# A change to a kernel

A Trainium2 kernel in raw Bass. Each change is traced through the code before it is run; then its result is given, and at the end why.

## The inputs

From the reference program:

~~~python
kernel_name = 'mk_early_fusion_d4_tok_img1024_r4_2449fb'
~~~

The reference program's inputs, by name, type and shape:

~~~text
x: float32 [4, 3, 96, 96]
txt: float32 [4, 512, 256]
L0_tok_W: float32 [256, 768]
L0_tok_b: float32 [256]
L0_tok_cls_token: float32 [1, 1, 256]
L0_tok_pos_embedding: float32 [1, 37, 256]
L0_attn_W_qkv: float32 [3072, 256]
L0_attn_W_out: float32 [256, 512]
L0_ffn_weight: float32 [256, 256]
L0_ffn_bias: float32 [256]
L1_attn_w_qkv: float32 [256, 768]
L1_attn_b_qkv: float32 [768]
L1_attn_w_out: float32 [256, 256]
L1_attn_b_out: float32 [256]
L1_ffn_w_gate: float32 [1024, 256]
L1_ffn_w_up: float32 [1024, 256]
L1_ffn_w_down: float32 [256, 1024]
L2_attn_Wq: float32 [256, 256]
L2_attn_bq: float32 [256]
L2_attn_Wk: float32 [256, 256]
L2_attn_bk: float32 [256]
L2_attn_Wv: float32 [256, 256]
L2_attn_bv: float32 [256]
L2_attn_Wo: float32 [256, 256]
L2_attn_bo: float32 [256]
L2_ffn_w_gate: float32 [704, 256]
L2_ffn_w_up: float32 [704, 256]
L2_ffn_w_down: float32 [256, 704]
L3_attn_log_A_real: float32 [64]
L3_attn_log_A_imag: float32 [64]
L3_attn_B_w: float32 [128, 256]
L3_attn_C_w: float32 [256, 128]
L3_attn_D_w: float32 [256, 256]
L3_ffn_shared_up: float32 [1024, 256]
L3_ffn_shared_gate: float32 [1024, 256]
L3_ffn_shared_down: float32 [256, 1024]
L3_ffn_routed_up: float32 [7, 1024, 256]
L3_ffn_routed_gate: float32 [7, 1024, 256]
L3_ffn_routed_down: float32 [7, 256, 1024]
L3_ffn_router_w: float32 [7, 256]
~~~

## The kernel

This version passes the check below. Parts that the changes do not touch are left out, as marked.

~~~python
from contextlib import ExitStack
import concourse.bass as bass
from concourse import mybir
F32 = mybir.dt.float32
BF16 = mybir.dt.bfloat16
I32 = mybir.dt.int32
ALU = mybir.AluOpType
ACT = mybir.ActivationFunctionType
AX = mybir.AxisListType
B = 4
D = 256
KD = D // 128
# ... lines 13 to 15 left out
TP = 110
NJ = 5
SP = TP * NJ
NT = B * NJ
# ... lines 20 to 28 left out
        sb = lambda name, shape, dt=F32: ctx.enter_context(nc.sbuf_tensor(name, shape, dt))
# ... lines 30 to 42 left out
def stage_tokens(k):
# ... lines 44 to 46 left out
    with ExitStack() as ctx:
        sb = lambda name, shape, dt=F32: ctx.enter_context(nc.sbuf_tensor(name, shape, dt))
        sem = lambda name: k.semaphore(name)
# ... lines 50 to 54 left out
        ps = ctx.enter_context(nc.psum_tensor("tok_ps", [NP, B, BANK], F32))
# ... lines 56 to 101 left out
def emit_layernorm(k, dve, base, ln, b, tiles, ready=None):
    nc = k.nc
    n = 0
    def link(ins):
        nonlocal n
        n += 1
        ins.then_inc(ln.chain, 1)
        dve.wait_ge(ln.chain, base * LN_LINKS + n)
    for j in range(tiles):
        last = nc.vector.bn_stats(ln.stats[:, j], k.h[0:TP, b * tiles + j])
    link(last)
    me, se, mo, so = (ln.stats[:, :, i] for i in (1, 2, 4, 5))
    diff, mean, dev, var, rstd, half = (ln.small[:, i, 0:tiles] for i in range(6))
    nc.vector.tensor_tensor(diff, me, mo, ALU.subtract)
# ... lines 116 to 126 left out
    for j in range(tiles if ready is not None else 0):
        nc.vector.tensor_scalar(ln.xn[:, j], k.h[0:TP, b * tiles + j], mean[:, j:j + 1], rstd[:, j:j + 1],
                                ALU.subtract, ALU.mult).then_inc(ready, 1)
# ... lines 130 to 132 left out
class LayerNorm:
    def __init__(self, sb, sem, tiles, kept=None):
        self.stats = sb("ln_stats", [TP, tiles, 6])
        self.small = sb("ln_small", [TP, 6, tiles])
        self.xn = sb("ln_xn", [TP, kept or tiles, D])
        self.chain = sem("ln_chain")
def stage_attention0(k):
# ... lines 140 to 146 left out
    with ExitStack() as ctx:
        sb = lambda name, shape, dt=F32: ctx.enter_context(nc.sbuf_tensor("a0_" + name, shape, dt))
        sem = lambda name: k.semaphore("a0_" + name)
# ... lines 150 to 154 left out
        ln = LayerNorm(sb, sem, NJ)
# ... lines 156 to 175 left out
        ps = ctx.enter_context(nc.psum_tensor("a0_ps", [128, 8, BANK], F32))
# ... lines 177 to 189 left out
        pv_mm, o_norm, ct_ps, ct_done, out_mm, h_done = (
            sem(n) for n in ("pv_mm", "o_norm", "ct_ps", "ct_done", "out_mm", "h_done"))
# ... lines 192 to 247 left out
        def _(act):
# ... lines 249 to 254 left out
            with act.Fori(0, B) as b:
# ... lines 256 to 316 left out
                for j in range(NJ):
                    act.wait_ge(ct_ps, b * NJ + j + 1)
                    act.wait_ge(out_mm, b * NJ + j + 1)
# ... lines 320 to 338 left out
        def _(dve):
# ... lines 340 to 342 left out
            dve.sem_inc(h_done, 2)
            for w in range(NW):
                dve.wait_ge(w_hi, w + 1)
                nc.vector.scalar_tensor_tensor(wlo[:, :, w * INNER:(w + 1) * INNER], wstage[:],
                                               SCALE if w in (3, 4) else 1.0,
                                               whi[:, :, w * INNER:(w + 1) * INNER], ALU.mult, ALU.subtract
                                               ).then_inc(w_lo, 1)
            with dve.Fori(0, B) as b:
                emit_layernorm(k, dve, b, ln, b, NJ, xn_ready)
                dve.wait_ge(x_hi, b + 1)
                nc.vector.tensor_tensor(xlo[:, :, 0:4 * TP], ps[:, 0:4:2, 0:4 * TP], xhi[:, :, 0:4 * TP], ALU.subtract)
                nc.vector.tensor_tensor(xlo[:, :, 4 * TP:SP], ps[:, 1:4:2, 0:TP], xhi[:, :, 4 * TP:SP], ALU.subtract
                                        ).then_inc(x_lo, 1)
                with dve.Fori(0, NW) as w:
                    for u in range(4):
                        dve.wait_ge(proj_hi, (b * NW + w) * 4 + u + 1 + CREDIT)
                        q = 4 + u % 2 * 2
                        nc.vector.tensor_tensor(stg[:, u, 1].rearrange("p (a c) -> p a c", a=2),
                                                ps[:, q:q + 2, 0:HALF],
                                                stg[:, u, 0].rearrange("p (a c) -> p a c", a=2), ALU.subtract
# ... lines 363 to 368 left out
                def second(head, u, hp, step):
# ... lines 370 to 392 left out
                    if 0 <= step - 3 < NJ:
# ... lines 394 to 397 left out
                        nc.vector.tensor_scalar(ctxo[:, i, bass.ds(head * DH, DH)],
# ... lines 399 to 401 left out
                for j in range(NJ):
                    dve.wait_ge(out_mm, b * NJ + j + 1 + 2)
                    nc.vector.tensor_tensor(k.h[0:TP, b * NJ + j], k.h[0:TP, b * NJ + j], ps[0:TP, 2 + j % 2, 0:D],
                                            ALU.add).then_inc(h_done, 1)
        @block.tensor
        def _(pe):
            pe.sem_inc(tr_mm, 2)
            pe.sem_inc(pv_mm, 2)
            pe.sem_inc(out_mm, 2)
            pe.wait_ge(w_lo, NW)
            pe.wait_ge(wout_in, 32)
            with pe.Fori(0, B) as b:
                for j in range(NJ):
                    pe.wait_ge(xn_ready, b * NJ + j + 1)
                    for c in range(2):
                        q, col = (2 * c, j * TP) if j < 4 else (2 * c + 1, 0)
                        ins = nc.tensor.transpose(ps[:, q, col:col + TP], ln.xn[:, j, c * 128:(c + 1) * 128],
                                                  k.ident[0:TP, 0:TP])
                    ins.then_inc(xT_ps, 1)
                with pe.Fori(0, NW) as w:
                    pe.wait_ge(x_lo, b + 1)
                    for u in range(4):
# ... lines 424 to 426 left out
                        for c in range(2):
                            wh = whi[:, c, bass.ds(w * INNER + u * 128, 128)]
                            wl = wlo[:, c, bass.ds(w * INNER + u * 128, 128)]
# ... lines 430 to 445 left out
                def first(head, u, hp, j):
                    n = b * HEADS + head
                    ku, vu, qu, qc = mixed[u][:, 0], mixed[u][:, 1], double[u][:, 0], double[u][:, 1]
                    if j == 0:
                        pe.wait_ge(landed[u], (b * HP + hp + 1) * 96)
                        if isinstance(head, int) and head == 0:
# ... lines 452 to 476 left out
                def second(head, u, hp, step):
# ... lines 478 to 521 left out
                    if 0 <= step - 3 < NJ:
# ... lines 523 to 525 left out
                        for j in range(i + 1):
                            ins = nc.tensor.matmul(ps[0:TP, 7, 0:DH],
                                                   pT[:, i % 2, j], v[:, j, bass.ds(head * DH, DH)],
# ... lines 529 to 532 left out
                for j in range(NJ + 1):
# ... lines 534 to 540 left out
                    if j >= 1:
                        i = j - 1
                        pe.wait_ge(ct_done, b * NJ + i + 1)
                        pe.wait_ge(h_done, b * NJ + i + 1)
# ... lines 545 to 547 left out
                        ins.then_inc(out_mm, 1)
ROUND = 1.5 * 2.0 ** 23
def stage_ffn0(k):
# ... lines 551 to 553 left out
    with ExitStack() as ctx:
        sb = lambda n, shape, dt=F32: ctx.enter_context(nc.sbuf_tensor("f0_" + n, shape, dt))
        sem = lambda n: k.semaphore("f0_" + n)
        ln = LayerNorm(sb, sem, NT)
# ... lines 558 to 577 left out
        ps = ctx.enter_context(nc.psum_tensor("f0_ps", [128, 4, BANK], F32))
        w_in, w_abs, w_mean, link, x_max, x_all, scales = (
            sem(n) for n in ("w_in", "w_abs", "w_mean", "link", "x_max", "x_all", "scales"))
        shifted, quantised, transposed, xq_done, out_mm, scaled, h_done = (
            sem(n) for n in ("shifted", "quantised", "transposed", "xq_done", "out_mm", "scaled", "h_done"))
# ... lines 583 to 588 left out
        def _(pool):
            pool.wait_ge(w_abs, 1)
            nc.gpsimd.partition_all_reduce(wall[:], wsum[:], 128, bass.bass_isa.ReduceOp.add).then_inc(w_mean, 1)
            for i in range(2):
                pool.wait_ge(x_max, i + 1)
                nc.gpsimd.partition_all_reduce(xall[:, i:i + 1], xmax[:, i:i + 1], TP, bass.bass_isa.ReduceOp.max
                                               ).then_inc(x_all, 1)
        @block.vector
        def _(dve):
# ... lines 598 to 607 left out
            emit_layernorm(k, dve, 0, ln, 0, NT)
            TS, TT, STT = nc.vector.tensor_scalar, nc.vector.tensor_tensor, nc.vector.scalar_tensor_tensor
            mean, var, rstd = (ln.small[:, i] for i in (1, 3, 4))
            (dmax, sa, sb_, ah, al, bh, bl, pa, ra, p1, e1, p2, e2, res, pm, lowm, eq, g0, pg, eg, rg, pc, ec,
             scale) = (fine[:, i] for i in range(24))
            for j in range(NT):
                last = TS(ln.xn[:, j], k.h[0:TP, j], mean[:, j:j + 1], None, ALU.subtract)
            chained(last)
            chained(nc.vector.tensor_reduce(dmax, ln.xn[:], AX.X, ALU.max, apply_absolute_value=True))
            def split(a, t, high, low):
                chained(STT(t, a, 4097.0, a, ALU.mult, ALU.subtract))
                chained(STT(high, a, 4097.0, t, ALU.mult, ALU.subtract))
                chained(TT(low, a, high, ALU.subtract))
            def product(a, b, p, e):
# ... lines 622 to 625 left out
                chained(TT(ra, pa, p, ALU.subtract))
# ... lines 627 to 632 left out
            chained(TT(res, res, e2, ALU.subtract))
            chained(TT(e1, e1, var, ALU.mult))
            chained(TT(res, res, e1, ALU.subtract))
# ... lines 636 to 651 left out
            chained(nc.vector.scalar_tensor_tensor(wq[:], w[:], thr[:, 0:1], wneg[:], ALU.is_gt, ALU.subtract))
# ... lines 653 to 661 left out
            chained(TT(pg, pg, eg, ALU.subtract))
            chained(TS(eg, g0, xall[:, 1:2], None, ALU.mult))
            chained(TT(pg, pg, eg, ALU.subtract))
# ... lines 665 to 670 left out
            for g in range(NG + 1):
                if g < NG:
                    u = g % 2
                    for tile in range(GROUP):
                        j = g * GROUP + tile
                        ins = TS(t[:, u, tile * D:(tile + 1) * D], ln.xn[:, j], inv[:, j:j + 1], ROUND,
# ... lines 677 to 681 left out
                    nc.vector.tensor_scalar(q[:, u].rearrange("p t c -> p (t c)"), t[:, u], ROUND, None, ALU.subtract
                                            ).then_inc(quantised, 1)
                if g >= 1:
                    i = g - 1
                    u = i % 2
                    dve.wait_ge(out_mm, i + 1)
# ... lines 688 to 698 left out
                    ins.then_inc(h_done, 1)
        @block.scalar
        def _(act):
            for g in range(NG):
                act.wait_ge(transposed, g + 1)
                if g >= 2:
                    act.wait_ge(out_mm, g - 1)
# ... lines 706 to 708 left out
        def _(pe):
            for g in range(NG + 1):
                if g < NG:
                    pe.wait_ge(quantised, g + 1)
# ... lines 713 to 720 left out
                if g >= 1:
# ... lines 722 to 730 left out
                    ins.then_inc(out_mm, 1)
# ... lines 732 to 758 left out
def ahead(head, n):
    return not isinstance(head, int) or 0 <= head + n < 16
def stage_attention16(k, name, rope, causal):
# ... lines 762 to 768 left out
    with ExitStack() as ctx:
        sb = lambda n, shape, dt=F32: ctx.enter_context(nc.sbuf_tensor(f"{name}_{n}", shape, dt))
        sem = lambda n: k.semaphore(f"{name}_{n}")
        ln = LayerNorm(sb, sem, NT, NJ)
# ... lines 773 to 798 left out
        ps = ctx.enter_context(nc.psum_tensor(name + "_ps", [128, 8, BANK], F32))
# ... lines 800 to 810 left out
        v_set, ctx_in, ctx_norm, out_mm, h_done = (
            sem(n) for n in ("v_set", "ctx_in", "ctx_norm", "out_mm", "h_done"))
# ... lines 813 to 849 left out
        def _(pool):
# ... lines 851 to 855 left out
            with pool.Fori(0, B) as b:
                for m in range(4 + 1):
                    if m < 4:
                        pool.wait_ge(high, b * 4 + m + 1)
                        nc.gpsimd.tensor_tensor(rest[:, m % 2], feat[:, m % 2], stg[:, m % 2, 0], ALU.subtract
                                                ).then_inc(rested, 1)
                    if m >= 1:
                        i = m - 1
                        pool.wait_ge(middle, b * 4 + i + 1)
                        nc.gpsimd.tensor_tensor(stg[:, i % 2, 2], rest[:, i % 2], stg[:, i % 2, 1], ALU.subtract
                                                ).then_inc(low, 1)
        @block.scalar
        def _(act):
# ... lines 869 to 886 left out
            def batch(b):
                def rows(head):
                    act.wait_ge(m_mm, b * HEADS + head + 1)
                    slot = bass.ds(head, 1)
# ... lines 891 to 893 left out
                def step(head, u, pair):
# ... lines 895 to 905 left out
                    if isinstance(head, int) and head == HH:
                        restack(0)
                def take(pair):
                    n = b * HEADS + pair * 2
                    act.wait_ge(pv_mm, n + 2 + 2)
                    nc.scalar.copy(pairs[:, bass.ds(pair, 1)].rearrange("p o (a c) -> p (o a) c", a=2),
# ... lines 912 to 924 left out
        def _(dve):
            dve.sem_inc(h_done, 2)
# ... lines 927 to 935 left out
            emit_layernorm(k, dve, 0, ln, 0, NT)
            mean, rstd = ln.small[:, 1], ln.small[:, 4]
            with dve.Fori(0, B) as b:
                for j in range(NJ):
                    t = b * NJ + j
                    nc.vector.tensor_scalar(ln.xn[:, j], k.h[0:TP, t], mean[:, bass.ds(t, 1)], rstd[:, bass.ds(t, 1)],
                                            ALU.subtract, ALU.mult).then_inc(xn_ready, 1)
# ... lines 943 to 962 left out
            def batch(b):
# ... lines 964 to 970 left out
                def split(head, u):
# ... lines 972 to 975 left out
                    nc.vector.tensor_tensor(nr[:, u], nm[:, u], m3[:, u, :, 0], ALU.subtract).then_inc(m_link, 1)
# ... lines 977 to 979 left out
                    nc.vector.tensor_tensor(m3[:, u, :, 2], nr[:, u], m3[:, u, :, 1], ALU.subtract).then_inc(m_split, 1)
                def place(head, u):
                    dve.wait_ge(pv_mm, b * HEADS + head + 1)
                    nc.vector.tensor_scalar(vh[:, u, :, u], v[:, bass.ds(b * NJ, NJ), bass.ds(head * DH, DH)],
# ... lines 984 to 996 left out
                def step(head, u, pair):
# ... lines 998 to 1003 left out
                    if isinstance(head, int) and head == HH + 1:
                        normalise(0)
                def out():
                    normalise(1)
                    for j in range(NJ):
                        dve.wait_ge(out_mm, b * NJ + j + 1 + 2)
                        nc.vector.tensor_tensor(k.h[0:TP, b * NJ + j], k.h[0:TP, b * NJ + j],
                                                ps[0:TP, 2 + j % 2, 0:D], ALU.add).then_inc(h_done, 1)
# ... lines 1012 to 1014 left out
        def _(pe):
            pe.sem_inc(out_mm, 2)
# ... lines 1017 to 1019 left out
            with pe.Fori(0, B) as b:
                for j in range(NJ):
                    pe.wait_ge(xn_ready, b * NJ + j + 1)
                    for c in range(2):
                        q, col = (2 * c, j * TP) if j < 4 else (2 * c + 1, 0)
                        ins = nc.tensor.transpose(ps[:, q, col:col + TP], ln.xn[:, j, c * 128:(c + 1) * 128],
# ... lines 1026 to 1047 left out
            def batch(b):
# ... lines 1049 to 1063 left out
                def part(stack, head, rows, c0, width):
                    return stack[0:rows, bass.ds(head, 1), c0:c0 + width].rearrange("p o c -> p (o c)")
# ... lines 1066 to 1089 left out
                def values(head, u, j):
# ... lines 1091 to 1097 left out
                    for a in range(2):
                        c0, c1 = max(a * HALF, kstart(j)), (a + 1) * HALF
                        if c0 < c1:
                            last = j == NJ - 1 or kstart(j + 1) >= c1
                            ins = nc.tensor.matmul(ps[0:64, 6 + a, c0 - a * HALF:HALF],
                                                   vh[0:rows, u, j].rearrange("p a f -> p (a f)"),
                                                   pT[0:rows, u, j, c0:c1], start=(u == 0 and j == 0),
                                                   stop=(u == 1 and last), skip_group_check=True)
                    if j == NJ - 1:
                        ins.then_inc(pv_mm, 1)
                def start():
                    for i in range(NJ):
                        scores(0, i, 0 if i == 0 else None)
                    for i in range(NJ):
                        scores(1, i)
                    maxima(0, 0)
                def step(head, u, pair):
                    if isinstance(head, int) and head == 0:
                        pe.wait_ge(h_done, b * NJ + 2)
                    for i in range(NJ):
                        if ahead(head, 2):
                            scores(head + 2, i, 1 if isinstance(head, int) and head + 2 == HH and i == 0 else None)
                        key_major(head, u, i)
                        if ahead(head, -1):
                            values(head - 1, 1 - u, i)
                        if i == 1 and ahead(head, 1):
                            maxima(head + 1, 1 - u)
                    if isinstance(head, int) and head in (HH - 1, HEADS - 1):
                        pe.wait_ge(st_mm, (b * HEADS + head + 1) * NJ)
                        pe.sem_inc(used[head // HH], 1)
                def finish():
                    for i in range(NJ):
                        values(HEADS - 1, 1, i)
                def out():
                    pe.wait_ge(ctx_norm, (b + 1) * 2)
                    for j in range(NJ):
                        pe.wait_ge(h_done, b * NJ + j + 1)
                        to = ps[0:TP, 2 + j % 2, 0:D]
                        for c in range(2):
                            nc.tensor.matmul(to, ctxT[:, c, j * TP:(j + 1) * TP], wout[:, c], start=(c == 0),
                                             stop=False)
                        nc.tensor.matmul(to, ones1[:], bout[:], start=False, stop=True).then_inc(out_mm, 1)
                return start, step, finish, out
            over_batches(pe, batch)
def stage_attention1(k):
    stage_attention16(k, "a1", True, False)
def stage_attention2(k):
    stage_attention16(k, "a2", False, True)
def pipeline(eng, n, step):
    assert n % 2 == 0
    step(0, 0, True, False)
    with eng.Fori(0, (n - 2) // 2) as i:
        step(i * 2 + 1, 1, True, True)
        step(i * 2 + 2, 0, True, True)
    step(n - 1, 1, True, True)
    step(n, 0, False, True)
def stage_ffn1(k):
    nc = k.nc
    F = 1024
    KF = F // 128
    with ExitStack() as ctx:
        sb = lambda n, shape, dt=F32: ctx.enter_context(nc.sbuf_tensor("f1_" + n, shape, dt))
        sem = lambda n: k.semaphore("f1_" + n)
        ln = LayerNorm(sb, sem, NT)
        w = sb("w", [128, 3, 2 * F])
        wneg = sb("wneg", [128, 2 * F])
        wq = sb("wq", [128, 3, 2 * F], BF16)
        wpart = sb("wpart", [128, 3, 2 * F // 32])
        wsum = sb("wsum", [128, 3])
        wall = sb("wall", [128, 3])
        wmean = sb("wmean", [128, 3])
        wscale = sb("wscale", [128, 3])
        rmax = sb("rmax", [TP, NT])
        sx = sb("sx", [TP, NT])
        ag = sb("ag", [TP, NT])
        agh = sb("agh", [TP, NT])
        cgu = sb("cgu", [TP, NT])
        q1 = sb("q1", [TP, D])
        q = sb("q", [TP, 2, D], BF16)
        xq = sb("xq", [128, 2, 2, TP], BF16)
        th = sb("th", [TP, F])
        gated = sb("gated", [TP, F])
        raw = sb("raw", [TP, 2, F])
        hq1 = sb("hq1", [TP, F])
        hq = sb("hq", [TP, 2, F], BF16)
        hT = sb("hT", [128, 2, KF, TP], BF16)
        sm = sb("sm", [TP, 2, 6])
        od = sb("od", [TP, 2])
        ps = ctx.enter_context(nc.psum_tensor("f1_ps", [128, 4, BANK], F32))
        psT = ctx.enter_context(nc.psum_tensor("f1_psT", [128, 2, 2 * BANK], BF16))
        pso = ctx.enter_context(nc.psum_tensor("f1_pso", [128, 2, BANK], F32))
        w_in = [sem(f"w_in{i}") for i in range(3)]
        w_abs, w_mean, link, xn_ready, w_done, scales = (
            sem(n) for n in ("w_abs", "w_mean", "link", "xn_ready", "w_done", "scales"))
        shifted, quantised, q_tr, xq_done, gu_mm, tanhed, products, chain, hq_done, h_tr, hT_done, out_mm, h_done = (
            sem(n) for n in ("shifted", "quantised", "q_tr", "xq_done", "gu_mm", "tanhed", "products", "chain",
                             "hq_done", "h_tr", "hT_done", "out_mm", "h_done"))
        block = ctx.enter_context(nc.Block())
        CHAIN = 9
        gate_w = wq[:, 0].rearrange("p (c n) -> p c n", c=2)
        up_w = wq[:, 1].rearrange("p (c n) -> p c n", c=2)
        down_w = wq[:, 2].rearrange("p (c n) -> p c n", c=KF)
        @block.sync
        def _(sp):
            for i, n in enumerate(("gate", "up", "down")):
                sp.dma_start(w[:, i].rearrange("p (c n) -> p c n", c=KF if i == 2 else 2),
                             k.ins["f1_" + n].rearrange("(c p) n -> p c n", p=128)).then_inc(w_in[i], 16)
        @block.gpsimd
        def _(pool):
            pool.wait_ge(w_abs, 3)
            nc.gpsimd.partition_all_reduce(wall[:], wsum[:], 128, bass.bass_isa.ReduceOp.add).then_inc(w_mean, 1)
        @block.vector
        def _(dve):
            links = 0
            def chained(ins):
                nonlocal links
                links += 1
                ins.then_inc(link, 1)
                dve.wait_ge(link, links)
            for i in range(3):
                dve.wait_ge(w_in[i], 16)
                chained(nc.vector.tensor_reduce(wpart[:, i], w[:, i].rearrange("p (a b) -> p a b", b=32), AX.X, ALU.add,
                                                apply_absolute_value=True))
                nc.vector.tensor_reduce(wsum[:, i:i + 1], wpart[:, i], AX.X, ALU.add).then_inc(w_abs, 1)
            emit_layernorm(k, dve, 0, ln, 0, NT, xn_ready)
            dve.wait_ge(xn_ready, NT)
            chained(nc.vector.tensor_reduce(rmax[:], ln.xn[:], AX.X, ALU.max, apply_absolute_value=True))
            chained(nc.vector.tensor_scalar(rmax[:], rmax[:], 1e-5, None, ALU.max))
            chained(nc.vector.reciprocal(sx[:], rmax[:]))
            nc.vector.tensor_scalar(sx[:], sx[:], 127.0, None, ALU.mult)
            dve.wait_ge(w_mean, 1)
            chained(nc.vector.tensor_scalar(wmean[:], wall[:], 1.0 / (D * F), 1e-5, ALU.mult, ALU.max))
            chained(nc.vector.reciprocal(wscale[:], wmean[:]))
            for i in range(3):
                chained(nc.vector.tensor_scalar(w[:, i], w[:, i], wscale[:, i:i + 1], None, ALU.mult))
                chained(nc.vector.tensor_scalar(wneg[:], w[:, i], -0.5, None, ALU.is_lt))
                chained(nc.vector.scalar_tensor_tensor(wq[:, i], w[:, i], 0.5, wneg[:], ALU.is_gt, ALU.subtract))
            chained(nc.vector.tensor_scalar(ag[:], rmax[:], wmean[0:TP, 0:1], 1.0 / 127.0, ALU.mult, ALU.mult))
            nc.vector.tensor_scalar(agh[:], ag[:], 0.5, None, ALU.mult)
            chained(nc.vector.tensor_scalar(cgu[:], rmax[:], wmean[0:TP, 1:2], 0.5 / 127.0, ALU.mult, ALU.mult))
            chained(nc.vector.tensor_tensor(cgu[:], cgu[:], ag[:], ALU.mult))
            dve.sem_inc(w_done, 1)
            dve.sem_inc(h_done, 2)
            dve.sem_inc(hT_done, 1)
            def quantise(t, u):
                nc.vector.tensor_scalar(q1[:], ln.xn[:, t], sx[:, bass.ds(t, 1)], ROUND, ALU.mult, ALU.add
                                        ).then_inc(shifted, 1)
                dve.wait_ge(shifted, t + 1)
                nc.vector.tensor_scalar(q[:, u], q1[:], ROUND, None, ALU.subtract).then_inc(quantised, 1)
            quantise(0, 0)
            def step(t, u, front, back):
                if front:
                    n = 0
                    def link_tile(ins):
                        nonlocal n
# ... lines 1253 to 1258 stand in the diff
                                                             ps[0:TP, 0:2], ALU.add, ALU.mult))
                    nc.vector.tensor_tensor(raw[:, u].rearrange("p (a c) -> p a c", a=2),
                                            gated[:].rearrange("p (a c) -> p a c", a=2), ps[0:TP, 2:4], ALU.mult
                                            ).then_inc(products, 1)
                    dve.wait_ge(products, t + 1)
# ... lines 1264 to 1271 stand in the diff
                    link_tile(nc.vector.tensor_scalar(sm[:, u, 4:5], sm[:, u, 3:4], 127.0, c, ALU.mult, ALU.mult))
                    link_tile(nc.vector.tensor_scalar(od[:, u:u + 1], sm[:, u, 2:3], wmean[0:TP, 2:3], 1.0 / 127.0,
                                                      ALU.mult, ALU.mult))
                    link_tile(nc.vector.tensor_scalar(hq1[:], raw[:, u], sm[:, u, 4:5], ROUND, ALU.mult, ALU.add))
                    link_tile(nc.vector.tensor_scalar(hq[:, u], hq1[:], ROUND, None, ALU.subtract))
                    dve.sem_inc(hq_done, 1)
                    assert n == CHAIN
                if back:
                    i = t - 1
                    dve.wait_ge(out_mm, i + 1)
                    nc.vector.scalar_tensor_tensor(k.h[0:TP, i], pso[0:TP, 1 - u, 0:D], od[:, 1 - u:2 - u],
                                                   k.h[0:TP, i], ALU.mult, ALU.add).then_inc(h_done, 1)
            pipeline(dve, NT, step)
        @block.scalar
        def _(act):
            nc.scalar.preload_act_table(ACT.Exp)
            act.wait_ge(w_done, 1)
            def copy_x(t, u):
                act.wait_ge(q_tr, t + 1)
                nc.scalar.copy(xq[:, u].rearrange("p c i -> p (c i)"), psT[:, 0, 0:2 * TP]).then_inc(xq_done, 1)
            copy_x(0, 0)
            def step(t, u, front, back):
                if front:
                    act.wait_ge(gu_mm, t + 1)
                    nc.scalar.activation(th[:].rearrange("p (a c) -> p a c", a=2), ps[0:TP, 0:2], ACT.Tanh,
                                         scale=agh[:, bass.ds(t, 1)]).then_inc(tanhed, 1)
                    if not (isinstance(t, int) and t == NT - 1):
                        copy_x(t + 1, 1 - u)
                if back:
                    i = t - 1
                    act.wait_ge(h_tr, i + 1)
                    nc.scalar.copy(hT[:, 1 - u].rearrange("p c i -> p (c i)"), psT[:, 1, 0:KF * TP]
                                   ).then_inc(hT_done, 1)
            pipeline(act, NT, step)
        @block.tensor
        def _(pe):
            pe.wait_ge(w_done, 1)
            def turn_x(t, u):
                pe.wait_ge(quantised, t + 1)
                for c in range(2):
                    ins = nc.tensor.transpose(psT[:, 0, c * TP:(c + 1) * TP], q[:, u, c * 128:(c + 1) * 128],
                                              k.identb[0:TP, 0:TP])
                ins.then_inc(q_tr, 1)
            turn_x(0, 0)
            def step(t, u, front, back):
                if front:
                    pe.wait_ge(xq_done, t + 1)
                    if not (isinstance(t, int) and t == 0):
                        pe.wait_ge(products, t)
                    for i, wt in enumerate((gate_w, up_w)):
                        for a in range(2):
                            for c in range(2):
                                ins = nc.tensor.matmul(ps[0:TP, 2 * i + a], xq[:, u, c],
                                                       wt[:, c, a * 512:(a + 1) * 512], start=(c == 0), stop=(c == 1))
                    ins.then_inc(gu_mm, 1)
                    if not (isinstance(t, int) and t == NT - 1):
                        turn_x(t + 1, 1 - u)
                if back:
                    i = t - 1
                    v = 1 - u
                    pe.wait_ge(hq_done, i + 1)
                    pe.wait_ge(hT_done, i + 1)
                    for c in range(KF):
                        ins = nc.tensor.transpose(psT[:, 1, c * TP:(c + 1) * TP], hq[:, v, c * 128:(c + 1) * 128],
                                                  k.identb[0:TP, 0:TP])
                    ins.then_inc(h_tr, 1)
                    pe.wait_ge(hT_done, i + 2)
                    pe.wait_ge(h_done, i + 1)
                    for c in range(KF):
                        ins = nc.tensor.matmul(pso[0:TP, v, 0:D], hT[:, v, c], down_w[:, c], start=(c == 0),
                                               stop=(c == KF - 1))
                    ins.then_inc(out_mm, 1)
# ... lines 1344 to 1365 left out
def stage_ffn2(k):
    nc = k.nc
    F = 704
    KF = 6
# ... lines 1370 to 1373 left out
    with ExitStack() as ctx:
        sb = lambda n, shape, dt=F32: ctx.enter_context(nc.sbuf_tensor("f2_" + n, shape, dt))
        sem = lambda n: k.semaphore("f2_" + n)
        ln = LayerNorm(sb, sem, NT)
# ... lines 1378 to 1395 left out
        hh = sb("hh", [128, 2, KF, TP], BF16)
        hl = sb("hl", [128, 2, KF, TP], BF16)
        ps = ctx.enter_context(nc.psum_tensor("f2_ps", [128, 8, BANK], F32))
# ... lines 1399 to 1402 left out
        products, h_quant, h_tr, h_hi, h_lo, out_mm, h_done = (
            sem(n) for n in ("products", "h_quant", "h_tr", "h_hi", "h_lo", "out_mm", "h_done"))
# ... lines 1405 to 1433 left out
        def _(act):
# ... lines 1435 to 1443 left out
            def step(t, u, front, back):
                if front:
                    act.wait_ge(gu_mm, t + 1)
                    nc.scalar.activation(th[:].rearrange("p (a c) -> p a c", a=2), ps[0:TP, 0:2, 0:FH], ACT.Tanh,
                                         scale=0.5).then_inc(tanhed, 1)
                    if not (isinstance(t, int) and t == NT - 1):
                        copy_x(t + 1, 1 - u)
                if back:
                    i, v = t - 1, 1 - u
                    act.wait_ge(h_tr, i + 1)
                    nc.scalar.copy(hh[:, v, 0:4].rearrange("p c i -> p (c i)"), ps[:, 5, 0:4 * TP])
                    nc.scalar.copy(hh[:, v, 4], ps[:, 6, 0:TP])
                    nc.scalar.copy(hh[0:64, v, 5], ps[0:64, 6, TP:2 * TP]).then_inc(h_hi, 1)
            pipeline(act, NT, step)
        @block.vector
        def _(dve):
            wl = 0
            def w_link(ins):
                nonlocal wl
                wl += 1
                ins.then_inc(w_chain, 1)
                dve.wait_ge(w_chain, wl)
            def w_low(f):
                dve.wait_ge(w_hi, f + 1)
                for hi, lo, r, at in FILLS[f][2]:
                    nc.vector.tensor_tensor(lo, ps[0:r, f % 2, at], hi, ALU.subtract).then_inc(w_lo, 1)
            done = 0
            for n in range(LOADS):
                dve.wait_ge(w_in[n % 2], 16 * (n // 2 + 1))
                cols, rows = (HC, WR) if n < 4 else (2 * F, 128)
                x = (wbuf[0:rows, n % 2, 0:cols]).rearrange("p (b s) -> p b s", s=16)
                emit_fp4(k, w_link, x, x, wax[0:rows, 0:cols].rearrange("p (b s) -> p b s", s=16),
                         wc[0:rows, 0:cols].rearrange("p (b s) -> p b s", s=16), wsm, rows)
                dve.sem_inc(w_quant, 1)
                while done < len(FILLS) and FILLS[done][0] < n:
                    w_low(done)
                    done += 1
            emit_layernorm(k, dve, 0, ln, 0, NT, xn_ready)
            while done < len(FILLS):
                w_low(done)
                done += 1
            dve.wait_ge(xn_ready, NT)
            dve.sem_inc(h_done, 1)
            blocks = lambda t: t.rearrange("p (b s) -> p b s", s=16)
            def quant(base, x, out, w, between=None):
                n = 0
                def link(ins):
                    nonlocal n
                    n += 1
                    ins.then_inc(chain, 1)
                    dve.wait_ge(chain, base + n)
                    if n == 6 and between is not None:
                        between()
                emit_fp4(k, link, blocks(x), blocks(out), blocks(ax[:, 0:w]), blocks(cnt[:, 0:w]), sm, TP)
                assert n == FP4_LINKS, n
            def quant_x(t, u):
                quant((t * 2 - 1) * FP4_LINKS if not isinstance(t, int) or t else 0, ln.xn[:, t], xq[:, u], D)
                dve.sem_inc(x_quant, 1)
            def x_low(t, u):
                dve.wait_ge(x_hi, t + 1)
                nc.vector.tensor_tensor(xl[:, u].rearrange("p c i -> p (c i)"), ps[:, 4, 0:2 * TP],
                                        xh[:, u].rearrange("p c i -> p (c i)"), ALU.subtract).then_inc(x_lo, 1)
            quant_x(0, 0)
            x_low(0, 0)
            def step(t, u, front, back):
                if front:
                    last = isinstance(t, int) and t == NT - 1
                    two = lambda s: s.rearrange("p (a c) -> p a c", a=2)
                    dve.wait_ge(tanhed, t + 1)
                    nc.vector.scalar_tensor_tensor(two(gated[:]), two(th[:]), 1.0, ps[0:TP, 0:2, 0:FH],
                                                   ALU.add, ALU.mult).then_inc(products, 1)
                    dve.wait_ge(products, t * 2 + 1)
                    nc.vector.scalar_tensor_tensor(two(hm[:]), two(gated[:]), 0.5, ps[0:TP, 2:4, 0:FH],
                                                   ALU.mult, ALU.mult).then_inc(products, 1)
                    if not last:
# ... lines 1519 to 1536 stand in the diff
            for f, (n, parts, dests) in enumerate(FILLS):
                pe.wait_ge(w_quant, n + 1)
                if f >= 2:
                    pe.wait_ge(w_lo, f - 1)
                for t, c, r, cols in parts:
                    ins = nc.tensor.transpose(ps[0:cols, f % 2, t * r:(t + 1) * r],
                                              wview(n)[:, t, c * 128:c * 128 + cols], k.ident[0:r, 0:r])
                ins.then_inc(w_tr, 1)
            pe.wait_ge(w_lo, len(FILLS))
            def turn_x(t, u):
                pe.wait_ge(x_quant, t + 1)
                for c in range(2):
                    ins = nc.tensor.transpose(ps[:, 4, c * TP:(c + 1) * TP], xq[:, u, c * 128:(c + 1) * 128],
                                              k.ident[0:TP, 0:TP])
                ins.then_inc(x_tr, 1)
            turn_x(0, 0)
            def step(t, u, front, back):
                if front:
                    pe.wait_ge(x_lo, t + 1)
                    if not (isinstance(t, int) and t == 0):
                        pe.wait_ge(products, t * 2)
                    for i in range(2):
                        for a in range(2):
                            at = slice(a * FH, (a + 1) * FH)
                            for c in range(2):
                                for n, (x, w) in enumerate(((xh, guh), (xh, gul), (xl, guh))):
                                    ins = nc.tensor.matmul(ps[0:TP, 2 * i + a, 0:FH], x[:, u, c], w[:, c, i, at],
                                                           start=(c == 0 and n == 0), stop=(c == 1 and n == 2))
                    ins.then_inc(gu_mm, 1)
                    if not (isinstance(t, int) and t == NT - 1):
                        turn_x(t + 1, 1 - u)
                if back:
                    i, v = t - 1, 1 - u
                    pe.wait_ge(h_quant, i + 1)
                    for c in range(KF):
                        r = rows_of(c)
                        ins = nc.tensor.transpose(ps[0:r, 5 + c // 4, c % 4 * TP:(c % 4 + 1) * TP],
                                                  hq[:, v, c * 128:c * 128 + r], k.ident[0:TP, 0:TP])
                    ins.then_inc(h_tr, 1)
                    pe.wait_ge(h_lo, i + 1)
                    pe.wait_ge(h_done, i + 1)
                    for c in range(KF):
                        r = rows_of(c)
                        for n, (x, w) in enumerate(((hh, dh), (hh, dl), (hl, dh))):
                            ins = nc.tensor.matmul(ps[0:TP, 7, 0:D], x[0:r, v, c], w[0:r, c],
                                                   start=(c == 0 and n == 0), stop=(c == KF - 1 and n == 2))
                    ins.then_inc(out_mm, 1)
            pipeline(pe, NT, step)
def stage_ffn3(k):
    nc = k.nc
    E = 8
    R = 7
    F = 1024
    KF = F // 128
    TC = 4
    CH = TC * TP
    NC = NT // TC
    BE = NC * KF
    LAG = 2
    SLOTS = 4
    NW = 3
    with ExitStack() as ctx:
        sb = lambda n, shape, dt=F32: ctx.enter_context(nc.sbuf_tensor("f3_" + n, shape, dt))
        sem = lambda n: k.semaphore("f3_" + n)
        ln = LayerNorm(sb, sem, NT, 2)
        router = sb("router", [128, KD, R])
        xf = sb("xf", [128, 2, KD, TP])
        xhi = sb("xhi", [128, KD, NTOK], BF16)
        xlo = sb("xlo", [128, KD, NTOK], BF16)
        logit = sb("logit", [TP, NT, R])
        prob = sb("prob", [TP, NT, R])
        first = sb("first", [TP, NT, R])
# ... lines 1609 to 1621 left out
        ps = ctx.enter_context(nc.psum_tensor("f3_ps", [128, 8, BANK], F32))
# ... lines 1623 to 1626 left out
        gu_mm, tanhed, chain, products, alo_done, down_mm, h_done = (
            sem(n) for n in ("gu_mm", "tanhed", "chain", "products", "alo_done", "down_mm", "h_done"))
        block = ctx.enter_context(nc.Block())
        def experts(eng, step, last):
            with eng.Fori(0, E // 2) as pair:
# ... lines 1632 to 1635 left out
                last(pair)
# ... lines 1637 to 1646 left out
        def _(dve):
# ... lines 1648 to 1653 left out
            emit_layernorm(k, dve, 0, ln, 0, NT)
            dve.sem_inc(products, 2)
            dve.sem_inc(h_done, 1)
            dve.sem_inc(xlo_done, 2)
            mean, rstd = ln.small[:, 1], ln.small[:, 4]
            def normalise(t, u):
                nc.vector.tensor_scalar(ln.xn[:, u], k.h[0:TP, t], mean[:, bass.ds(t, 1)], rstd[:, bass.ds(t, 1)],
                                        ALU.subtract, ALU.mult).then_inc(xn_ready, 1)
            normalise(0, 0)
            def rest(t, u, front, back):
                if front:
                    if not (isinstance(t, int) and t == NT - 1):
                        normalise(t + 1, 1 - u)
                    dve.wait_ge(x_copied, t + 1 + 2)
                    cols = bass.ds(t * TP, TP)
                    nc.vector.tensor_tensor(xlo[:, :, cols], xf[:, u], xhi[:, :, cols], ALU.subtract
# ... lines 1670 to 1678 left out
            TT(logit[:], logit[:], over(best), ALU.subtract).then_inc(expd, 1)
# ... lines 1680 to 1699 left out
            def add_out(e, c):
                dve.wait_ge(down_mm, (e * NC + c + 1) * KF + SLOTS)
                for j in range(TC):
                    t = c * TC + j
                    ins = STT(k.h[0:TP, t], ps[0:TP, DOWN + j, 0:D],
                              share[:].rearrange("p e t -> p (e t)")[:, bass.ds(e * NT + t, 1)],
                              k.h[0:TP, t], ALU.mult, ALU.add)
                ins.then_inc(h_done, 1)
            def step(e, p, c, start):
                for f in range(KF):
# ... lines 1710 to 1718 left out
                    if f == LAG and not start:
                        if isinstance(c, int):
# ... lines 1721 to 1725 left out
        def _(act):
# ... lines 1727 to 1729 left out
            def split_hi(e, p, i):
                if i == 0:
                    act.wait_ge(w_in, (e + 1) * 16)
                if i == 2 and not isinstance(e, int):
                    act.wait_ge(down_mm, (e - 1) * BE + SLOTS)
                nc.scalar.copy(whi[:, p, i], wst[:, i]).then_inc(w_hi, 1)
            def turn(t, u, front, back):
                if front:
# ... lines 1738 to 1742 left out
                    nc.scalar.copy(xhi[:, :, bass.ds(t * TP, TP)], src).then_inc(x_copied, 1)
                if back:
# ... lines 1745 to 1751 left out
            def step(e, p, c, start):
                for f in range(KF):
                    act.wait_ge(gu_mm, (e * NC + c) * KF + f + 1)
                    nc.scalar.activation(th[:, f % 2], ps[:, f % 2, 0:CH], ACT.Tanh, scale=0.5).then_inc(tanhed, 1)
                    if isinstance(c, int) and f in (2, 4, 6):
# ... lines 1757 to 1759 left out
        def _(pool):
            pool.sem_inc(alo_done, 2)
            def split_lo(e, p, i):
                pool.wait_ge(w_hi, e * NW + i + 1)
                nc.gpsimd.tensor_tensor(wlo[:, p, i], wst[:, i], whi[:, p, i], ALU.subtract).then_inc(w_lo, 1)
            for i in range(NW):
                split_lo(0, 0, i)
            def step(e, p, c, start):
                for f in range(KF):
                    n = (e * NC + c) * KF + f
                    pool.wait_ge(products, n + 1 + 2)
                    nc.gpsimd.tensor_tensor(alo[:, f % SLOTS], act32[:, f % 2], ahi[:, f % SLOTS], ALU.subtract
                                            ).then_inc(alo_done, 1)
                    if isinstance(c, int) and f in (3, 5, 7):
# ... lines 1774 to 1776 left out
        def _(pe):
# ... lines 1778 to 1780 left out
            def turn(t, u, front, back):
                if front:
                    pe.wait_ge(xn_ready, t + 1)
                    pe.wait_ge(x_copied, t + 1)
                    for c in range(KD):
                        ins = nc.tensor.transpose(ps[:, u, c * TP:(c + 1) * TP], ln.xn[:, u, c * 128:(c + 1) * 128],
                                                  k.ident[0:TP, 0:TP])
                    ins.then_inc(x_tr, 1)
                if back:
# ... lines 1790 to 1798 left out
            def down(n, p, f, head=None):
                if head is not None:
                    pe.wait_ge(h_done, head + 1)
# ... lines 1802 to 1810 left out
            def step(e, p, c, start):
                base = (e * NC + c) * KF
                if isinstance(c, int):
                    pe.wait_ge(w_lo, (e + 1) * NW)
                for f in range(KF):
                    pe.wait_ge(products, base + f + 1)
                    for i in range(2):
                        n = 0
                        for x, ww in ((xhi, whi), (xhi, wlo), (xlo, whi)):
                            for q in range(KD):
                                col = q * F + f * 128
                                ins = nc.tensor.matmul(ps[:, 2 * i + f % 2, 0:CH], ww[:, p, i, col:col + 128],
                                                       x[:, q, bass.ds(c * CH, CH)], start=(n == 0), stop=(n == 5))
# ... lines 1824 to 1827 left out
                    elif not start:
                        down(base + f - LAG, p if not isinstance(c, int) else 1 - p, f - LAG + KF)
            def last(pair):
                for f in range(LAG):
                    down((pair * 2 + 2) * BE - LAG + f, 1, KF - LAG + f)
            experts(pe, step, last)
def stage_attention3(k):
# ... lines 1835 to 1838 left out
    with ExitStack() as ctx:
        sb = lambda n, shape, dt=F32: ctx.enter_context(nc.sbuf_tensor("s3_" + n, shape, dt))
        sem = lambda n: k.semaphore("s3_" + n)
        ln = LayerNorm(sb, sem, NT)
# ... lines 1843 to 1860 left out
        w_in, xn_ready, link, logs, x_tr, xT_done, bu_mm, chain, states, y_mm, h_done = (
            sem(n) for n in ("w_in", "xn_ready", "link", "logs", "x_tr", "xT_done", "bu_mm", "chain", "states",
                             "y_mm", "h_done"))
# ... lines 1864 to 1873 left out
        def _(dve):
# ... lines 1875 to 1880 left out
            emit_layernorm(k, dve, 0, ln, 0, NT, xn_ready)
# ... lines 1882 to 1884 left out
            TS, TT, STT = nc.vector.tensor_scalar, nc.vector.tensor_tensor, nc.vector.scalar_tensor_tensor
# ... lines 1886 to 1916 left out
            for i, n in enumerate(STEPS):
                src_re, src_im = (turn_re, turn_im) if i == 0 else (tr, ti)
                if i:
# ... lines 1920 to 1922 left out
                    chained(TT(tr, a1, a2, ALU.subtract))
# ... lines 1924 to 1932 left out
                STT(cos[:, n:n + m], cos[:, 0:m], tr, t1[:, 0:m], ALU.mult, ALU.subtract)
                chained(STT(sin[:, n:n + m], sin[:, 0:m], tr, t2[:, 0:m], ALU.mult, ALU.add))
            dve.sem_inc(h_done, 2)
            halves = lambda a: a.rearrange("p (a c) -> p a c", a=2)
            def step(b, u, front, back):
                if front:
# ... lines 1939 to 1952 left out
                if back:
                    for j in range(NJ):
                        t = (b - 1) * NJ + j
                        dve.wait_ge(y_mm, t + 1)
                        nc.vector.tensor_tensor(k.h[0:TP, t], psy[0:TP, j % 2, 0:D], k.h[0:TP, t], ALU.add
                                                ).then_inc(h_done, 1)
            pipeline(dve, B, step)
        @block.scalar
        def _(act):
# ... lines 1962 to 1964 left out
            def step(b, u, front, back):
                if front:
                    if not (isinstance(b, int) and b < 2):
# ... lines 1968 to 1976 left out
        def _(pe):
            pe.wait_ge(w_in, 3 * 16)
            def step(b, u, front, back):
                if front:
                    pe.wait_ge(xn_ready, NT)
                    for i, js in enumerate(GROUPS):
                        if not (isinstance(b, int) and b == 0 and i < 2):
                            pe.wait_ge(xT_done, b * GN + i - (0, 2, 1)[i])
                        for c in range(KD):
                            for j in js:
                                col = (c * len(js) + j - js[0]) * TP
                                ins = nc.tensor.transpose(psx[:, i % 2, col:col + TP],
                                                          ln.xn[:, b * NJ + j, c * 128:(c + 1) * 128],
# ... lines 1990 to 1992 left out
                    if not (isinstance(b, int) and b == 0):
# ... lines 1994 to 2001 left out
                if back:
                    v = 1 - u
                    pe.wait_ge(states, b)
                    for j in range(NJ):
                        pe.wait_ge(h_done, (b - 1) * NJ + j + (2 if j == 0 else 1))
# ... lines 2007 to 2110 left out
~~~

## The check

Each version is built for the chip and then run in the instruction-level simulator with its race detector on. The run must end, and the outputs must be finite and agree with the reference within bounds. A version can fail by a data race, a semaphore race, a deadlock, NaN or inf, wrong values, a read of memory that it has not written, or a refusal by the build. The simulator fills memory that was never written with NaN and refuses most reads of bytes that still belong to an earlier tile.

## Change 1, to the kernel above

~~~diff
--- before.py
+++ after.py
@@ -1253,6 +1253,8 @@
                         n += 1
                         ins.then_inc(chain, 1)
                         dve.wait_ge(chain, t * CHAIN + n)
+                    if not (isinstance(t, int) and t == NT - 1):
+                        quantise(t + 1, 1 - u)
                     dve.wait_ge(tanhed, t + 1)
                     link_tile(nc.vector.scalar_tensor_tensor(gated[:].rearrange("p (a c) -> p a c", a=2),
                                                              th[:].rearrange("p (a c) -> p a c", a=2), 1.0,
@@ -1264,8 +1266,6 @@
                     c = cgu[:, bass.ds(t, 1)]
                     link_tile(nc.vector.tensor_reduce(sm[:, u, 0:1], raw[:, u], AX.X, ALU.max,
                                                       apply_absolute_value=True))
-                    if not (isinstance(t, int) and t == NT - 1):
-                        quantise(t + 1, 1 - u)
                     link_tile(nc.vector.tensor_tensor(sm[:, u, 1:2], sm[:, u, 0:1], c, ALU.mult))
                     link_tile(nc.vector.tensor_scalar(sm[:, u, 2:3], sm[:, u, 1:2], 1e-5, None, ALU.max))
                     link_tile(nc.vector.reciprocal(sm[:, u, 3:4], sm[:, u, 2:3]))
@@ -1519,18 +1519,26 @@
                         quant_x(t + 1, 1 - u)
                     dve.wait_ge(products, t * 2 + 2)
                     quant((t * 2 + (1 if last else 2)) * FP4_LINKS, hm[:], hq[:, u], F,
-                          None if last else lambda: x_low(t + 1, 1 - u))
+                          lambda: lows(t, u, back, last))
                     dve.sem_inc(h_quant, 1)
                 if back:
-                    i, v = t - 1, 1 - u
-                    dve.wait_ge(h_hi, i + 1)
-                    nc.vector.tensor_tensor(hl[:, v, 0:4].rearrange("p c i -> p (c i)"), ps[:, 5, 0:4 * TP],
-                                            hh[:, v, 0:4].rearrange("p c i -> p (c i)"), ALU.subtract)
-                    nc.vector.tensor_tensor(hl[:, v, 4], ps[:, 6, 0:TP], hh[:, v, 4], ALU.subtract)
-                    nc.vector.tensor_tensor(hl[0:64, v, 5], ps[0:64, 6, TP:2 * TP], hh[0:64, v, 5], ALU.subtract
-                                            ).then_inc(h_lo, 1)
-                    dve.wait_ge(out_mm, i + 1)
-                    nc.vector.tensor_tensor(k.h[0:TP, i], k.h[0:TP, i], ps[0:TP, 7, 0:D], ALU.add).then_inc(h_done, 1)
+                    if not front:
+                        h_low(t - 1, 1 - u)
+                    dve.wait_ge(out_mm, t)
+                    nc.vector.tensor_tensor(k.h[0:TP, t - 1], k.h[0:TP, t - 1], ps[0:TP, 7, 0:D], ALU.add
+                                            ).then_inc(h_done, 1)
+            def lows(t, u, back, last):
+                if back:
+                    h_low(t - 1, 1 - u)
+                if not last:
+                    x_low(t + 1, 1 - u)
+            def h_low(i, v):
+                dve.wait_ge(h_hi, i + 1)
+                nc.vector.tensor_tensor(hl[:, v, 0:4].rearrange("p c i -> p (c i)"), ps[:, 5, 0:4 * TP],
+                                        hh[:, v, 0:4].rearrange("p c i -> p (c i)"), ALU.subtract)
+                nc.vector.tensor_tensor(hl[:, v, 4], ps[:, 6, 0:TP], hh[:, v, 4], ALU.subtract)
+                nc.vector.tensor_tensor(hl[0:64, v, 5], ps[0:64, 6, TP:2 * TP], hh[0:64, v, 5], ALU.subtract
+                                        ).then_inc(h_lo, 1)
             pipeline(dve, NT, step)
         @block.tensor
         def _(pe):
~~~

### Trace

1. The hunks in order.
- ffn1 `step`: `quantise(t + 1, 1 - u)` moves above `dve.wait_ge(tanhed, t + 1)`. It touches `q1`, `q[:, 1-u]`, `shifted`, `quantised`.
- ffn1: the same call is removed after the `raw` reduce.
- ffn2 `step`: `between` becomes `lambda: lows(t, u, back, last)`. The inline low-part block becomes `h_low`, run inside `quant` at link 6 when `front` and `back`, or directly when not `front`. It touches `hl`, `hh`, `ps` banks 5 and 6, `h_hi`, `h_lo`. The residual add keeps its place, with `i` spelled as `t - 1`.

2. Does the earlier write of `q[:, 1-u]` overrun its reader? That slot held tile t-1, read by `turn_x(t-1)`, whose last transpose raises `q_tr` to t. DVE in step t-1 waited `tanhed >= t`. That needs ACT's `gu_mm >= t`, which needs PE's `xq_done >= t`, which needs `copy_x(t-1)` after `q_tr >= t`. So the transposes of tile t-1 are finished.
- t=0: slot 1 has no reader yet.
- t=1: slot 0 was read by `turn_x(0)`, covered by `tanhed >= 1`.
- t=19: `isinstance(t, int) and t == NT - 1` skips the call.

Only the second transpose increments. The Trainium skill's TensorE page says MATMULs start and complete in program order, and a transpose is one, so the first is covered too.

3. Is single-buffered `q1` still safe? For t >= 1, quantise(t) is followed in step t-1 by many `link_tile` waits on later DVE instructions, so its read of `q1` is over. At t=0 there is a new adjacency: `quantise(0, 0)` ends with a read of `q1` into `q[:, 0]`, and the next DVE instruction is the write of `q1` for tile 1, with no wait between.

This is a write after a read on one engine. The VectorE page warns about same-engine read after write, where a later read overtakes a landing write. Here the later instruction must stream its own input through the pipe before writing, and the earlier one's inputs enter the pipe first; the PSUM page calls the VectorE queue strict FIFO. Both cover the same 256 columns. The two writes of `q1` are separated by `dve.wait_ge(shifted, t + 1)`. The data order holds; a detector demanding a semaphore even here would be the one exposure.

4. Do the ffn1 counts hold? quantise(t+1) makes `shifted` t+2 and waits for t+2. `CHAIN = 9` counts the `link_tile` calls: gated, reduce, three `sm` links, `sm` 4:5, `od`, `hq1`, `hq`. That is nine, and quantise uses none.

5. Did the old place of quantise order anything else? PE reaches `turn_x(t+1)` sooner.
- `psT[:, 0]` was read by `copy_x(t)`, and PE already waited `xq_done >= t+1`.
- `copy_x(t+1)` writes `xq[:, 1-u]`, last read by step t-1's matmuls, and ACT waited `gu_mm >= t+1`.
- `ps` banks 0 to 3 in step t+1 wait `products >= t+1`, explicit and unchanged.
- `th` is rewritten after `gu_mm`, itself behind `products`, which follows the read of `th`.
- quantise waits only on its own `shifted`, so no cycle appears. `sx` was written before later chained DVE instructions, and `ln.xn` is behind `xn_ready >= NT`.

6. Can ffn2 deadlock now that `h_low(t-1)` runs before `h_quant` reaches t+1? At middle trip t=5, DVE waits `h_hi >= 5` inside quant of tile 5.
- ACT must finish tanh 5 (already seen by DVE) and `copy_x(6, ...)`, then wait `h_tr >= 5`.
- PE step 5 does the gate/up matmuls, then `turn_x(6)` waiting `x_quant >= 7`, which DVE supplied in `quant_x(t + 1, 1 - u)` before this quant. PE then waits `h_quant >= 5`, supplied at the end of DVE step 4.

PE transposes, ACT copies, and `h_hi` reaches 5. PE next waits `h_lo >= 5`, raised here, and `h_done >= 5`: initial 1 plus tiles 0 to 3, the last added in DVE step 4. Then `out_mm` reaches 5, which DVE waits after quant. The `copy_x` body is left out, but its product is what x_low waits as `x_hi >= 7`, and the tile-6 transpose it needs is already issued.

7. First and last trips.
- t=0: `back` is False, so lows runs only `x_low(1, 1)`, as before.
- t=19: `last` skips x_low and quant_x. lows runs `h_low(18, 0)`; PE has no turn_x and ACT no copy_x, and `h_quant >= 19` stands from step 18.
- t=20: `front` is False, so `h_low(19, 1)` runs after `h_quant` 20, then the add of tile 19.

Each tile raises `h_lo` once, 20 in all. `lows` and `h_low` are defined before `pipeline(dve, NT, step)` calls step, so the names resolve. `t - 1` and `1 - u` are the same values as before in loop trips.

8. Memory in the new h_low position.
- `hl[:, v]` for tile t-1 was last read by the tile t-3 matmuls; DVE waited `out_mm >= t-1` in step t-1, covering tile t-2 as well.
- `hh[:, v]` is written by ACT before `h_hi`; the increment is on the third copy of a strict FIFO engine.
- The next ACT write of that slot is two tiles later, behind `h_tr`, which PE reaches only after waiting `h_lo`.
- Rows 64 to 127 of chunk 5 are neither written nor read, since PE uses `x[0:r, v, c]`.

9. PSUM banks. h_low reads banks 5 and 6 after ACT's reads end, with PE held at `h_lo`. When released, PE writes bank 7 while x_low reads bank 4. ACT's read of bank 4 ended before `x_hi`, and PE rewrites bank 4 only in `turn_x(t+2)` after `x_lo >= t+2`. PE's next writes to 5 and 6 need `h_quant >= t+1`, later in DVE order than h_low. Bank 7 is read after `out_mm >= t`, and the next write waits `h_done`. No two engines share a bank unordered.

10. Does h_low disturb the open quantisation? `emit_fp4` is left out, but its operands are passed as `hm`, `hq[:, u]`, `ax`, `cnt`, `sm`. h_low writes only `hl` and increments only `h_lo`. The hook fires after `dve.wait_ge(chain, base + n)`, so chain counts are unchanged. `hq[:, u]` being written held tile t-2, whose transposes precede `out_mm >= t-1`. Each DVE instruction in h_low has one PSUM and one SBUF input and an SBUF output, which is legal.

11. Weighing: no cycle, no missing wait and no changed arithmetic was found. The riskiest new access is the early write of `q[:, 1-u]`, closed by the previous trip's `dve.wait_ge(tanhed, t + 1)`; the `q1` write-after-read at t=0 is the residual doubt. The forecast is a pass.

Verdict before the run: it passes the check (chance of passing: 88 in 100).

### Result

The version failed with a data race.

~~~text
RaceCondition: Single-core race (core 0)
WRITE(f1_q1) without proper synchronization with prior op READ(f1_q1) which is DVE instruction #2363, but this WRITE is only synchronized with DVE instructions through #2362.
Prior Instruction I-8235 : DVE TensorScalarPtr wait:S[f1_shifted]>=1 out=[dt.bfloat16@f1_q_set:[[512, 110], [1, 256]]] in=[dt.float32@f1_q1_set:[[256, 110], [1, 256]], 12582912] op0=AluOpType.subtract reverse0=False op1=AluOpType.bypass reverse1=False apply_transpose=False is_tensor_scalar_addr=False is_scalar_tensor_tensor=False is_tensor_tensor_scan=False negate_second_output=False  update:S[f1_quantised]++1
Current Instruction I-8236 : DVE TensorScalarPtr out=[dt.float32@f1_q1_set:[[256, 110], [1, 256]]] in=[dt.float32@f1_ln_xn_set+256:[[5120, 110], [1, 256]], dt.float32@f1_sx_set+1:[[20, 110], [1, 1]], 12582912] op0=AluOpType.mult reverse0=False op1=AluOpType.add reverse1=False apply_transpose=False is_tensor_scalar_addr=False is_scalar_tensor_tensor=False is_tensor_tensor_scan=False negate_second_output=False  update:S[f1_shifted]++1
~~~

## Trying a fix

Step 3 found it: I-8235 is `quantise(0, 0)` reading `q1`, DVE instruction #2363; I-8236 is tile 1 overwriting it, synchronized only through #2362, the write counted by `shifted`. The overwrite must wait for the read's `quantised` increment.

~~~diff
--- before.py
+++ after.py
@@ -1255,4 +1255,5 @@
                         dve.wait_ge(chain, t * CHAIN + n)
                     if not (isinstance(t, int) and t == NT - 1):
+                        dve.wait_ge(quantised, t + 1)
                         quantise(t + 1, 1 - u)
                     dve.wait_ge(tanhed, t + 1)
~~~

Before `quantise(t + 1, 1 - u)`, exactly t+1 calls have raised `quantised`, so the wait counts the last read of `q1` and depends on no other engine. It also orders the next increment after those that PE's `wait_ge(quantised, t + 1)` counts. No cycle arises. A second fault in the moved `h_low` could still show, but its waits on `h_hi`, `out_mm` and `h_quant` close when recounted, so a pass is likely. Chance of passing: 91 in 100.

The patched version passed the check.

The run confirms that a wait on `quantised` orders the rewrite of `q1` after its read; the patched version was not run on a chip. It cures the fault and leaves every moved line in place. It gives up back-to-back issue of the two bodies at the first trip. For t of 1 or more, the previous step's `link_tile` waits already cover that read. The same wait could instead stand at the end of `quantise`. Of the three waits that the try gives to `h_low`, only the one on `h_hi` is its own: the Vector engine waits for `out_mm` before the residual add, and PE waits for `h_quant`. That recount also rests on ffn2's `copy_x` and on `emit_fp4`, which are left out.

## Why change 1 failed

The detector's message decides the case: Vector queue order alone does not count as ordering a write after a read. Before the change `dve.wait_ge(tanhed, t + 1)` stood between: tanh of tile 0 follows `gu_mm`, `xq_done`, `q_tr` and `quantised >= 1`.

For a chip the harm is unclear: the stale reads that the Trainium skill's VectorE page measures are same-engine reads after writes.

The trace in hindsight. Step 3 found the exact pair, "with no wait between", and then closed it with "The data order holds". That rested on the queue being strict FIFO and on an argument about pipe streaming. The check includes a race detector, and step 3 itself named "a detector demanding a semaphore even here" before setting it aside.

The printed code pointed the other way: the read's only increment is `quantised`, on which the Vector engine did not wait until the patched version. Step 11 then called this the "residual doubt" and ranked `q[:, 1-u]` as the riskiest access. Its finding of "no missing wait" is false: for this detector the wait on the read of `q1` was missing.

To carry over. When a Vector call that writes a single scratch buffer is moved up beside an earlier call that reads it, find a wait that covers that read's completion, directly, through a later instruction of the same engine or through another engine, at the first trip as well as in the loop; queue order alone did not satisfy this detector.
